# A change to a kernel

A Trainium2 kernel in raw Bass. Each change is traced through the code before it is run; then its result is given, and at the end why.

## The inputs

From the reference program:

~~~python
kernel_name = 'mk_flamingo_gated_d2_seqx_r8_2fed6c'
~~~

The reference program's inputs, by name, type and shape:

~~~text
x: float32 [8, 128, 256]
ctx_2048: float32 [8, 128, 256]
g_xattn: float32 [2]
g_ffn: float32 [2]
L0_xattn_ssm_kernel: float32 [16, 256]
L0_xattn_D: float32 [16]
L0_ffn_w_gate: float32 [256, 8]
L0_ffn_w_gate_up: float32 [8, 256, 256]
L0_ffn_w_down: float32 [8, 128, 256]
L0_ffn_w_sh_gate_up: float32 [256, 1024]
L0_ffn_w_sh_down: float32 [512, 256]
L1_ffn_w_router: float32 [256, 32]
L1_ffn_corr_bias: float32 [32]
L1_ffn_gate_w: float32 [32, 256, 176]
L1_ffn_up_w: float32 [32, 256, 176]
L1_ffn_down_w: float32 [32, 176, 256]
L1_ffn_sh_gate_w: float32 [256, 352]
L1_ffn_sh_up_w: float32 [256, 352]
L1_ffn_sh_down_w: float32 [352, 256]
~~~

## The kernel

This version passes the check below. Parts that the changes do not touch are left out, as marked.

~~~python
from contextlib import ExitStack
import numpy as np
import concourse.bass as bass
from concourse import mybir
from concourse.alu_op_type import AluOpType as ALU
F32 = mybir.dt.float32
F32R = mybir.dt.float32r
BF16 = mybir.dt.bfloat16
U32 = mybir.dt.uint32
ACT = mybir.ActivationFunctionType
AX = mybir.AxisListType
P = 128
B, S, D = 8, 128, 256
T = B * S
KT = D // P
HALF = 512
NHALF = T // HALF
HB = HALF // S
A_HEADS, A_HD = 16, 8
C_HEADS, C_HD = 16, 16
TH = P // C_HD
HQ = 4
NQ = C_HEADS // HQ
TOEP = 4
EPS = 1e-5
# ... lines 26 to 28 left out
EXPERTS = [8, 32]
TOPK = [2, 6]
GROUPS, GSIZE, TOPG = 8, 4, 4
HID = [128, 176]
SHARED = [4, 3]
ROUTED = [E * M // P for E, M in zip(EXPERTS, HID)]
NT = [s + r for s, r in zip(SHARED, ROUTED)]
CHUNK = 16
GU = 2 * KT * P
WCOLS = GU + D
def build(nc, a, out):
    with ExitStack() as ctx:
# ... lines 41 to 44 left out
        X = sb("X", [P, B, D])
        xh = sb("xh", [P, B, D])
        xT_hi = sb("xT_hi", [P, KT, T], F32R)
        xT_lo = sb("xT_lo", [P, KT, T], F32R)
        ident = sb("ident", [P, P])
        ident_bf = sb("ident_bf", [P, P], BF16)
        gates = sb("gates", [P, 4])
        tgates = sb("tgates", [P, 4])
        bnst = sb("bnst", [P, B, 6])
        mv = sb("mv", [P, B, 2])
        rstd = sb("rstd", [P, B])
        nt1 = sb("nt1", [P, B])
        nt2 = sb("nt2", [P, B])
        magic = sb("magic", [P, B], U32)
# ... lines 59 to 63 left out
        w_raw = sb("w_raw", [P, 2, WCOLS])
        bias1 = sb("bias1", [P, EXPERTS[1]])
        wr = [sb(f"wr{n}", [P, KT, EXPERTS[n]]) for n in range(2)]
        h_hi = [sb(f"h_hi{k}", [P, T], F32R) for k in range(2)]
        h_lo = [sb(f"h_lo{k}", [P, T], F32R) for k in range(2)]
        w_hi = [sb(f"w_hi{k}", [P, WCOLS], F32R) for k in range(2)]
        w_lo = [sb(f"w_lo{k}", [P, WCOLS], F32R) for k in range(2)]
        ARENA = 15 * 1024
        arena = sb("arena", [P, ARENA])
        at = [0]
# ... lines 74 to 88 left out
        at[0] = 0
        sg = take(T)
        hh = take(T)
        cb = [take(T) for _ in range(2)]
# ... lines 93 to 98 stand in the diff
        scan = [counts[:, n, :, :] for n in range(2)]
        ties, picked = counts[:, 2, :, 0:EXPERTS[1]], counts[:, 3, :, 0:EXPERTS[1]]
# ... lines 101 to 104 left out
        at[0] = 0
        Sm = [take(HQ, S) for _ in range(2)]
        Pm = [[take(HQ, S) for _ in range(NQ)] for _ in range(2)]
# ... lines 108 to 113 stand in the diff
        psum = ctx.enter_context(nc.psum_tensor("psum", [P, 8, HALF], F32))
        bank = [psum[:, k, :] for k in range(8)]
        in_x = [sem(f"in_x{h}") for h in range(NHALF)]
# ... lines 117 to 119 left out
        in_toep = [sem(f"in_toep{k}") for k in range(TOEP)]
        pool_const, pool_kbd0, pool_v1 = sem("pool_const"), sem("pool_kbd0"), sem("pool_v1")
        dve_step = sem("dve_step")
        act_gates = sem("act_gates")
        norm_ready = sem("norm_ready")
        xt_ready = sem("xt_ready")
        xt_out = sem("xt_out")
        xlo_ready = sem("xlo_ready")
        kv_ready, conv_done, prod_ready, conv_out = (sem(n) for n in
            ("kv_ready", "conv_done", "prod_ready", "conv_out"))
# ... lines 130 to 136 stand in the diff
        c_in = [[sem(f"c_in{n}_{k}") for k in range(2)] for n in range(2)]
        (xr_ready, q_T, q_out, s_ready, mx_ready, sm_ready, exp_done, pt_ready, pt_out, pv_ready, o_out) = (
            sem(n) for n in ("xr_ready", "q_T", "q_out", "s_ready", "mx_ready", "sm_ready", "exp_done",
                             "pt_ready", "pt_out", "pv_ready", "o_out"))
        c_stats = sem("c_stats")
        out_done = sem("out_done")
        comb_dram = [nc.dram_tensor("comb_rows0", (EXPERTS[0], T), F32, kind="Internal").ap(),
                     nc.dram_tensor("comb_rows1", (ROUTED[1] * P // CHUNK, T), F32, kind="Internal").ap()]
# ... lines 145 to 152 stand in the diff
            sp.dma_start(lag_rows[:, P:], a["lags"]).then_inc(in_lags, 16)
            sp.dma_start(skip[:], a["skip"].unsqueeze(1)).then_inc(in_lags, 16)
            sp.dma_start(kT, a["ctx_T_rev"]).then_inc(in_kT, 16)
            sp.wait_ge(lags_ready, 2)
            sp.dma_start(lag_dram, lag_rows[:]).then_inc(lags_out, 16)
            sp.wait_ge(lags_out, 16)
# ... lines 159 to 163 left out
            with sp.Fori(1, A_HEADS // TOEP) as i:
                for k in range(TOEP):
                    sp.wait_ge(conv_done, TOEP * i + (k + 1 - TOEP))
                    load_toep(TOEP * i + k, k)
            sp.wait_ge(pool_kbd0, 1)
            for h in range(TH):
                rows = slice(h * C_HD, (h + 1) * C_HD)
                for t in range(KT):
                    sp.dma_start(KBD[rows, :, t, h, :], a["ctx_T"][t, rows]).then_inc(in_kbd, 16)
# ... lines 173 to 179 stand in the diff
                        src = comb_dram[0][r].unsqueeze(0).broadcast_to([P, T])
                        sp.dma_start(cb[k], src).then_inc(c_in[n][k], 16)
                    else:
                        c = P // CHUNK
                        src = comb_dram[1][bass.ds(r * c, c), :].unsqueeze(1).broadcast_to([c, CHUNK, T])
                        sp.dma_start(cb[k], src).then_inc(c_in[n][k], 16)
# ... lines 186 to 201 left out
                with sp.Fori(0, routed_pairs[n] - 1) as i:
                    for k in range(2):
                        t = 2 * i + (SHARED[n] + k)
                        weights(t, (SHARED[n] + k) % 2)
# ... lines 206 to 212 stand in the diff
            for q in range(B // 2):
                sp.wait_ge(x_new, 8 + q + 1)
                sp.dma_start(out[2 * q:2 * q + 2].rearrange("b s d -> s b d"), X[:, 2 * q:2 * q + 2, :]).then_inc(out_done, 16)
            sp.wait_ge(out_done, 16 * (B // 2))
        @block.gpsimd
        def _(pool):
# ... lines 219 to 240 left out
            pool.affine_select(out=cmask[:], in_=cmask[:], compare_op=ALU.is_ge, fill=MASK,
                               base=0, pattern=[[0, HQ], [-1, S]], channel_multiplier=1).then_inc(pool_const, 1)
# ... lines 243 to 254 stand in the diff
                act.dma_start(wr[n][:], a[f"wr{n}"]).then_inc(in_small, 16)
            act.dma_start(bias1[:], a["bias1"].unsqueeze(0).broadcast_to([P, EXPERTS[1]])).then_inc(in_small, 16)
            act.dma_start(V[:], a["ctx_v"]).then_inc(in_V, 16)
            act.wait_ge(in_gates, 16)
            act.activation(tgates[:], gates[:], ACT.Tanh).then_inc(act_gates, 1)
# ... lines 260 to 304 stand in the diff
                for t in range(3, S0):
                    step(t, t % 2)
# ... lines 307 to 309 left out
                step(N - 2, N % 2)
                step(N - 1, (N - 1) % 2, last=True)
                for h in range(NHALF):
# ... lines 313 to 318 stand in the diff
                act.copy(qc[k], bank[6][:, 0:D].rearrange("p (t s) -> p t s", t=KT)).then_inc(q_out, 1)
            def exponentials(b, k, j):
                act.wait_ge(sm_ready, NQ * b + (j + 1))
                act.activation(Pm[k][j], Sm[j % 2], ACT.Exp, scale=C_HD ** -0.5).then_inc(exp_done, 1)
            def attend(b, k, last=False, ahead=True):
                for j in range(NQ):
                    act.wait_ge(pt_ready, NQ * b + (j + 1))
                    act.copy(PTs[j % 2], bank[4 + j % 2].rearrange("p (h s) -> p h s", h=HQ)).then_inc(pt_out, 1)
                    if not last:
                        exponentials(b + 1, 1 - k, j)
                    if j == 1 and ahead:
                        queries(b + 2, k)
# ... lines 331 to 334 left out
            attend(0, 0)
            with act.Fori(0, 2) as i:
# ... lines 337 to 342 stand in the diff
        @block.vector
        def _(dve):
            class Chain:
                def __init__(self):
                    self.n = 0
                def add(self, ins):
                    ins.then_inc(dve_step, 1)
                    self.n += 1
                def wait(self):
                    dve.wait_ge(dve_step, self.n)
                def link(self, ins):
                    self.add(ins)
                    self.wait()
# ... lines 356 to 376 stand in the diff
            q3 = qT.rearrange("p t (b s) -> p (t b) s", b=B)
            def weigh(h, k, first=False):
# ... lines 379 to 383 left out
                dve.tensor_tensor(prod[k], y, q, ALU.mult).then_inc(prod_ready, 1)
            def reduce(h, k):
                dve.wait_ge(prod_ready, h + 1)
                dve.tensor_reduce(oA[:, :, bass.ds(h * A_HD, A_HD)], prod[k], AX.X, ALU.add).then_inc(conv_out, 1)
            dve.memset(lag_rows[:, 0:P], 0.0).then_inc(lags_ready, 1)
            dve.wait_ge(in_lags, 32)
            dve.tensor_tensor(lag_rows[:, P:P + 1], lag_rows[:, P:P + 1], skip[:], ALU.add).then_inc(lags_ready, 1)
            for b in range(B):
# ... lines 392 to 400 stand in the diff
            reduce(0, 0)
            with dve.Fori(0, A_HEADS // 2 - 1) as i:
                for k in range(2):
# ... lines 404 to 420 stand in the diff
                chain.wait()
                kth = top8[:, :, K - 1:K].broadcast_to([P, B, E])
                above, tied = picked[:, :, 0:E], ties[:, :, 0:E]
                chain.add(dve.tensor_tensor(above, v, kth, ALU.is_gt))
                chain.add(dve.tensor_tensor(tied, v, kth, ALU.is_equal))
                chain.wait()
                chain.add(dve.tensor_reduce(rs[0], above, AX.X, ALU.add))
                cur, shift = 0, 1
                first = scan[0][:, :, 16:16 + E]
                chain.add(dve.tensor_copy(first, tied))
                chain.wait()
                chain.add(dve.tensor_scalar(rs[1], rs[0], -1.0, float(K), ALU.mult, ALU.add))
                while shift < E:
                    link(dve.tensor_tensor(scan[1 - cur][:, :, 16:16 + E], scan[cur][:, :, 16:16 + E],
                                           scan[cur][:, :, 16 - shift:16 - shift + E], ALU.add))
                    cur, shift = 1 - cur, 2 * shift
                link(dve.tensor_tensor(scan[1 - cur][:, :, 16:16 + E], scan[cur][:, :, 16:16 + E], over(rs[1], E), ALU.is_le))
# ... lines 438 to 444 stand in the diff
            def route0(q):
                E, K = EXPERTS[0], TOPK[0]
                e, p, sel, c = (rt[k][:, :, 0:E] for k in (1, 2, 3, 4))
# ... lines 448 to 456 left out
            def groups1(q):
                E = EXPERTS[1]
# ... lines 459 to 480 left out
                link(dve.tensor_tensor(s4, s4, over(gm, GSIZE), ALU.mult))
                link(dve.tensor_tensor(s4, s4, over(fill, GSIZE), ALU.add))
            def route1(q):
# ... lines 484 to 489 stand in the diff
                    dve.wait_ge(q["whi_gu"], t + 1)
                    dve.tensor_tensor(w_lo[k][:, :GU], w_raw[:, k, :GU], w_hi[k][:, :GU].bitcast(F32),
                                      ALU.subtract).then_inc(q["wlo_gu"], 1)
                def step(t, k, r=None, last=False):
                    if not last:
                        split_gu(t + 1, 1 - k)
                    dve.wait_ge(q["whi_d"], t + 1)
# ... lines 497 to 537 stand in the diff
                with dve.Fori(0, routed_pairs[n] - 1) as i:
                    for k in range(2):
# ... lines 540 to 556 stand in the diff
            def less_maximum(b, j, first=False):
                scores = bank[j].rearrange("p (h s) -> p h s", h=HQ)
                dve.wait_ge(s_ready, NQ * b + (j + 1))
                dve.tensor_reduce(mx[j % 2], scores, AX.X, ALU.max).then_inc(mx_ready, 1)
                dve.wait_ge(mx_ready, NQ * b + (j + 1))
                if not (first and j < 2):
                    dve.wait_ge(exp_done, NQ * b + (j - 1))
                dve.tensor_tensor(Sm[j % 2], scores, over(mx[j % 2], S), ALU.subtract).then_inc(sm_ready, 1)
            def add_heads(b):
# ... lines 566 to 569 left out
                dve.tensor_scalar(rC[1], rC[0], tgates[:, 1:2], None, ALU.mult).then_inc(o_out, 1)
                dve.wait_ge(o_out, 4 * b + 2)
                dve.tensor_tensor(oC, o[:, :, 0:C_HD], over(rC[1], C_HD), ALU.mult).then_inc(o_out, 1)
                dve.wait_ge(o_out, 4 * b + 3)
                xb = X[:, bass.ds(b, 1), :].rearrange("p o d -> p (o d)")
# ... lines 575 to 586 stand in the diff
                for j in range(NQ):
                    if not last:
# ... lines 589 to 618 stand in the diff
                pe.wait_ge(in_toep[slot], landed)
                if not first:
                    pe.wait_ge(prod_ready, h - 1)
                near, far = toep[slot][:, 0:P], toep[slot][:, P:D]
                kv0, kv1 = (kv[k][:, t * B:(t + 1) * B].rearrange("p b j i -> p (b j i)") for t in range(KT))
# ... lines 624 to 633 stand in the diff
                for k in range(TOEP):
                    convolve(TOEP * i + k, k, 16 * i + 16)
            pe.wait_ge(conv_out, A_HEADS)
            for q in range(B // 2):
                for b in (2 * q, 2 * q + 1):
                    for t in range(KT):
                        c = (b % 2) * D + t * P
                        mm = pe.transpose(bank[q][:, c:c + P], oA[:, t * B + b, :], ident[:])
# ... lines 642 to 688 stand in the diff
                down(1, 1)
                pe.wait_ge(q["comb_ready"], 1)
                pe.wait_ge(q["silu_done"], 5)
                pe.wait_ge(q["h_done"], 5)
                for h in range(NHALF):
                    for b in range(h * HB, (h + 1) * HB):
                        c = (b - h * HB) * S
                        mm = pe.transpose(bank[h][0:E, c:c + S], comb[:, b, 0:E], ident[:])
                    mm.then_inc(q["comb_T"], 1)
                pe.wait_ge(q["comb_copied"], 2)
                for t in range(3, S0):
                    gate_up(t, t % 2)
                    down(t - 1, (t - 1) % 2)
                with pe.Fori(0, routed_pairs[n] - 1) as i:
# ... lines 703 to 719 stand in the diff
                if not isinstance(b, int) or b > 0:
                    pe.wait_ge(q_out, b)
                for t in range(KT):
                    mm = pe.transpose(bank[6][:, t * S:(t + 1) * S], xr[k][:, t * P:(t + 1) * P], ident[:])
                mm.then_inc(q_T, 1)
# ... lines 725 to 731 stand in the diff
                pe.matmul(bank[j], qc[k][:, t, :], KBD[:, bass.ds(b, 1), t, h:h + HQ, :].rearrange("p o h s -> p (o h s)"),
                          start=False, stop=True).then_inc(s_ready, 1)
            def values(b, j, wait_out=True):
                pe.wait_ge(pt_out, NQ * b + (j + 1))
                if j == 0 and wait_out:
                    pe.wait_ge(o_out, 4 * b - 1)
                for h in range(HQ):
                    head = HQ * j + h
                    c = head * (C_HD + 1)
                    mm = pe.matmul(bank[7][:, c:c + C_HD + 1], PTs[j % 2][:, h, :],
# ... lines 742 to 744 left out
            def attend(b, k, first=False, last=False, ahead=True):
                for j in range(NQ):
                    if not last:
                        scores(b + 1, 1 - k, j)
                    pe.wait_ge(exp_done, NQ * b + (j + 1))
                    if not (first and j < 2):
                        pe.wait_ge(pt_out, NQ * b + (j - 1))
                    for h in range(HQ):
                        mm = pe.transpose(bank[4 + j % 2][:, h * S:(h + 1) * S], Pm[k][j][:, h, :], ident[:])
                    mm.then_inc(pt_ready, 1)
                    if j == 1 and ahead:
                        queries(b + 2, k)
                    if j > 0:
# ... lines 758 to 763 stand in the diff
            for b in range(2):
# ... lines 765 to 820 left out
~~~

## The check

Each version is built for the chip and then run in the instruction-level simulator with its race detector on. The run must end, and the outputs must be finite and agree with the reference within bounds. A version can fail by a data race, a semaphore race, a deadlock, NaN or inf, wrong values, a read of memory that it has not written, or a refusal by the build. The simulator fills memory that was never written with NaN and refuses most reads of bytes that still belong to an earlier tile.

## Change 1, to the kernel above

~~~diff
--- before.py
+++ after.py
@@ -93,6 +93,7 @@
         combT = take(T)
         yT = take(KT, T)
         xT = take(KT, T)
+        router_words = at[0]
         rt = [take(B, EXPERTS[1]) for _ in range(8)]
         half_words = take(5, B, 16 + EXPERTS[1]).rearrange("p n b e -> p (n b e)").bitcast(BF16)
         counts = half_words.rearrange("p (n b e) -> p n b e", n=10, b=B)
@@ -108,6 +109,7 @@
         PTs = [take(HQ, S) for _ in range(2)]
         qc = [take(KT, S) for _ in range(2)]
         xr = [take(D) for _ in range(2)]
+        at[0] = router_words
         mx = [take(HQ) for _ in range(2)]
         oC = take(C_HEADS, C_HD)
         rC = [take(C_HEADS) for _ in range(2)]
@@ -130,7 +132,7 @@
         oT_ready = sem("oT_ready")
         x_new = sem("x_new")
         names = ("logits", "logits_kept", "router_in", "router_act", "comb_ready", "comb_T", "comb_copied",
-                 "comb_out", "whi_gu", "whi_d", "wlo_gu", "wlo_d", "gu_done", "down_done", "silu_done",
+                 "comb_out", "whi_gu", "whi_d", "first_lo", "wlo_gu", "wlo_d", "gu_done", "down_done", "silu_done",
                  "sc_done", "h_done", "hhi_done", "hlo_done", "y_bank", "y_copied", "yT_ready", "x_full")
         L = [{name: sem(f"{name}{n}") for name in names} for n in range(2)]
         w_in = [[sem(f"w_in{n}_{k}") for k in range(2)] for n in range(2)]
@@ -145,8 +147,13 @@
         lag_dram = nc.dram_tensor("lag_rows_dram", (A_HEADS, P + D), F32, kind="Internal").ap()
         def over(ap, *shape):
             return ap.unsqueeze(len(ap.shape)).broadcast_to([*ap.shape, shape[0]])
-        XBANK = [[2, 3], [5, 6]]
+        XBANK = [[[5, 6], [7, 4]], [[2, 3], [5, 6]]]
+        LOGITS = [5, 4]
         routed_pairs = [ROUTED[n] // 2 for n in range(2)]
+        def turn(t, h):
+            return 2 * h + t + 1 if isinstance(t, int) and t < 2 else 2 * t + (h + 1)
+        def turn_before(t, h):
+            return turn(t - 1, h) if isinstance(t, int) else 2 * t + (h - 1)
         block = ctx.enter_context(nc.Block())
         @block.sync
         def _(sp):
@@ -173,7 +180,10 @@
             def expert_loads(n):
                 q, R = L[n], ROUTED[n]
                 def weights(t, k):
-                    sp.wait_ge(q["wlo_d"], t + 1)
+                    if isinstance(t, int) and t < 2:
+                        sp.wait_ge(q["first_lo"], 2 * t + 2)
+                    else:
+                        sp.wait_ge(q["wlo_d"], t - 1)
                     sp.dma_start(w_raw[:, k, :], a[f"w{n}"][t + 2]).then_inc(w_in[n][k], 16)
                 def combine(r, k):
                     if n == 0:
@@ -206,7 +216,7 @@
                         sp.wait_ge(q["sc_done"], 4 * i + 2 * (k + 1))
                         combine(2 * i + (k + 2), k)
             expert_loads(0)
-            sp.wait_ge(L[0]["wlo_d"], NT[0])
+            sp.wait_ge(L[0]["wlo_d"], NT[0] - 2)
             for k in range(2):
                 sp.dma_start(w_raw[:, k, :], a["w1"][k]).then_inc(w_in[1][k], 16)
             expert_loads(1)
@@ -243,12 +253,19 @@
             pool.memset(KBD[:], 0.0).then_inc(pool_kbd0, 1)
             pool.wait_ge(in_V, 16)
             pool.memset(V[:, :, :, C_HD:], 1.0).then_inc(pool_v1, 1)
+            for q in L:
+                for t in range(2):
+                    for cols, high in ((slice(0, GU), q["whi_gu"]), (slice(GU, WCOLS), q["whi_d"])):
+                        pool.wait_ge(high, t + 1)
+                        pool.tensor_tensor(w_lo[t][:, cols], w_raw[:, t, cols], w_hi[t][:, cols].bitcast(F32),
+                                           ALU.subtract).then_inc(q["first_lo"], 1)
         @block.scalar
         def _(act):
             for h in range(NHALF):
                 act.dma_start(X[:, h * HB:(h + 1) * HB, :],
                               a["x"][h * HB:(h + 1) * HB].rearrange("b s d -> s b d")).then_inc(in_x[h], 16)
             act.dma_start(gates[:], a["gates"].unsqueeze(0).broadcast_to([P, 4])).then_inc(in_gates, 16)
+            act.wait_ge(in_toep[1], 16)
             for k in range(2):
                 act.dma_start(w_raw[:, k, :], a["w0"][k]).then_inc(w_in[0][k], 16)
             for n in range(2):
@@ -260,45 +277,63 @@
             for n, (h, t) in enumerate((h, t) for h in range(2) for t in range(KT)):
                 act.wait_ge(xt_ready, n + 1)
                 act.copy(qT[:, t, h * HALF:(h + 1) * HALF], bank[2 * t + h]).then_inc(xt_out, 1)
+            def first_high(n):
+                for t in range(2):
+                    act.wait_ge(w_in[n][t], 16)
+                    act.copy(w_hi[t][:, :GU], w_raw[:, t, :GU]).then_inc(L[n]["whi_gu"], 1)
+                    act.copy(w_hi[t][:, GU:], w_raw[:, t, GU:]).then_inc(L[n]["whi_d"], 1)
             def experts(n, transposed):
                 q, S0, N = L[n], SHARED[n], NT[n]
                 def split_gu(t, k, landed=None):
                     act.wait_ge(w_in[n][k], 16 * (t // 2 + 1) if landed is None else landed)
-                    if not (isinstance(t, int) and t < 2):
-                        act.wait_ge(q["gu_done"], 2 * t - 2)
+                    act.wait_ge(q["gu_done"], turn(0, 1) if isinstance(t, int) and t == 2 else 2 * t - 2)
                     act.copy(w_hi[k][:, :GU], w_raw[:, k, :GU]).then_inc(q["whi_gu"], 1)
+                def silu(t, h):
+                    act.wait_ge(q["gu_done"], turn(t, h))
+                    act.activation(sg[:, h * HALF:(h + 1) * HALF], bank[2 * h], ACT.Silu).then_inc(q["silu_done"], 1)
+                def high(t, k, h):
+                    cols = slice(h * HALF, (h + 1) * HALF)
+                    act.wait_ge(q["h_done"], turn(t, h))
+                    act.copy(h_hi[k][:, cols], hh[:, cols]).then_inc(q["hhi_done"], 1)
                 def step(t, k, landed=None, last=False):
                     if not last:
                         split_gu(t + 1, 1 - k, landed)
-                    if not (isinstance(t, int) and t < 2):
-                        act.wait_ge(q["down_done"], t - 1)
+                    act.wait_ge(q["down_done"], t - 1)
                     act.copy(w_hi[k][:, GU:], w_raw[:, k, GU:]).then_inc(q["whi_d"], 1)
                     for h in range(NHALF):
-                        act.wait_ge(q["gu_done"], 2 * t + (h + 1))
-                        act.activation(sg[:, h * HALF:(h + 1) * HALF], bank[2 * h], ACT.Silu).then_inc(q["silu_done"], 1)
+                        silu(t, h)
                     for h in range(NHALF):
-                        cols = slice(h * HALF, (h + 1) * HALF)
-                        act.wait_ge(q["h_done"], 2 * t + (h + 1))
-                        act.copy(h_hi[k][:, cols], hh[:, cols]).then_inc(q["hhi_done"], 1)
-                split_gu(0, 0)
-                for h in range(NHALF):
-                    cols = slice(h * HALF, (h + 1) * HALF)
+                        high(t, k, h)
+                def x_high(h):
                     for t in range(KT):
                         act.wait_ge(xt_ready, 4 * transposed + KT * h + t + 1)
-                        act.copy(xT[:, t, cols], bank[XBANK[h][t]]).then_inc(q["x_full"], 1)
+                        act.copy(xT_hi[:, t, h * HALF:(h + 1) * HALF], bank[XBANK[n][h][t]]).then_inc(xt_out, 1)
+                def x_whole(h):
                     for t in range(KT):
-                        act.wait_ge(q["x_full"], KT * h + t + 1)
-                        act.copy(xT_hi[:, t, cols], xT[:, t, cols]).then_inc(xt_out, 1)
+                        act.wait_ge(xlo_ready, 4 * (transposed - 1) + KT * h + t + 1)
+                        act.copy(xT[:, t, h * HALF:(h + 1) * HALF], bank[XBANK[n][h][t]]).then_inc(q["x_full"], 1)
+                x_high(0)
+                x_whole(0)
+                silu(0, 0)
+                high(0, 0, 0)
+                silu(1, 0)
+                x_high(1)
+                x_whole(1)
+                high(1, 1, 0)
+                silu(0, 1)
+                high(0, 0, 1)
                 E = EXPERTS[n]
                 if n == 0:
                     act.wait_ge(q["router_in"], 1)
                     act.activation(rt[1][:, :, 0:E], rt[0][:, :, 0:E], ACT.Exp).then_inc(q["router_act"], 1)
                 else:
                     act.wait_ge(q["logits"], 1)
-                    act.activation(rt[1][:, :, 0:E], bank[4][:, 0:B * E].rearrange("p (b e) -> p b e", b=B),
+                    act.activation(rt[1][:, :, 0:E], bank[LOGITS[n]][:, 0:B * E].rearrange("p (b e) -> p b e", b=B),
                                    ACT.Sigmoid).then_inc(q["logits_kept"], 1)
-                for t in range(3):
-                    step(t, t % 2)
+                silu(1, 1)
+                high(1, 1, 1)
+                split_gu(2, 0)
+                step(2, 0)
                 for h in range(NHALF):
                     act.wait_ge(q["comb_T"], h + 1)
                     act.copy(combT[0:E, h * HALF:(h + 1) * HALF], bank[h][0:E, :]).then_inc(q["comb_copied"], 1)
@@ -313,6 +348,7 @@
                     for t in range(KT):
                         act.wait_ge(q["y_bank"], KT * h + t + 1)
                         act.copy(yT[:, t, h * HALF:(h + 1) * HALF], bank[4 + 2 * t + h]).then_inc(q["y_copied"], 1)
+            first_high(0)
             experts(0, 1)
             def queries(b, k):
                 act.wait_ge(q_T, b + 1)
@@ -337,6 +373,7 @@
                 for k in range(2):
                     attend(2 * i + (1 + k), (1 + k) % 2)
             attend(5, 1)
+            first_high(1)
             attend(6, 0, ahead=False)
             attend(7, 1, last=True, ahead=False)
             experts(1, 2)
@@ -356,21 +393,34 @@
             chain = Chain()
             link = chain.link
             link(dve.memset(magic[:], RSQRT_MAGIC + 1))
-            def statistics():
-                for b in range(B):
-                    chain.add(dve.bn_aggr(mv[:, b, :], bnst[:, b, :]))
+            STEPS = 13
+            def statistics_step(h, m):
+                half = slice(h * HB, (h + 1) * HB)
+                y, v, t = rstd[:, half], nt2[:, half], nt1[:, half]
                 chain.wait()
-                link(dve.tensor_scalar(nt2[:], mv[:, :, 1], EPS, None, ALU.add))
-                link(dve.tensor_scalar(nt1[:].bitcast(U32), nt2[:].bitcast(U32), 1, 0xFFFFFFFF,
-                                       ALU.logical_shift_right, ALU.bitwise_xor))
-                link(dve.tensor_tensor(rstd[:].bitcast(U32), nt1[:].bitcast(U32), magic[:], ALU.add))
-                for _ in range(3):
-                    link(dve.scalar_tensor_tensor(out=nt1[:], in0=rstd[:], scalar=-0.5, in1=rstd[:], op0=ALU.mult, op1=ALU.mult))
-                    link(dve.tensor_tensor(nt1[:], nt1[:], nt2[:], ALU.mult))
-                    link(dve.scalar_tensor_tensor(out=rstd[:], in0=nt1[:], scalar=1.5, in1=rstd[:], op0=ALU.add, op1=ALU.mult))
+                if m == 0:
+                    for b in range(h * HB, (h + 1) * HB):
+                        chain.add(dve.bn_aggr(mv[:, b, :], bnst[:, b, :]))
+                elif m == 1:
+                    chain.add(dve.tensor_scalar(v, mv[:, half, 1], EPS, None, ALU.add))
+                elif m == 2:
+                    chain.add(dve.tensor_scalar(t.bitcast(U32), v.bitcast(U32), 1, 0xFFFFFFFF,
+                                                ALU.logical_shift_right, ALU.bitwise_xor))
+                elif m == 3:
+                    chain.add(dve.tensor_tensor(y.bitcast(U32), t.bitcast(U32), magic[:, half], ALU.add))
+                elif m % 3 == 1:
+                    chain.add(dve.scalar_tensor_tensor(out=t, in0=y, scalar=-0.5, in1=y, op0=ALU.mult, op1=ALU.mult))
+                elif m % 3 == 2:
+                    chain.add(dve.tensor_tensor(t, t, v, ALU.mult))
+                else:
+                    chain.add(dve.scalar_tensor_tensor(out=y, in0=t, scalar=1.5, in1=y, op0=ALU.add, op1=ALU.mult))
+            def statistics(h, first=0, last=STEPS):
+                for m in range(first, last):
+                    statistics_step(h, m)
             def batch_statistics(b):
                 chain.add(dve.bn_stats(bnst[:, b, :], X[:, b, :]))
             def norm_rows(b0, b1):
+                chain.wait()
                 for b in range(b0, b1):
                     dve.tensor_scalar(xh[:, b, :], X[:, b, :], mv[:, b, 0:1], rstd[:, b:b + 1],
                                       ALU.subtract, ALU.mult).then_inc(norm_ready, 1)
@@ -392,9 +442,9 @@
                 if b % HB == 0:
                     dve.wait_ge(in_x[b // HB], 16)
                 batch_statistics(b)
-            chain.wait()
-            statistics()
-            norm_rows(0, B)
+                if b % HB == HB - 1:
+                    statistics(b // HB)
+                    norm_rows(b + 1 - HB, b + 1)
             dve.wait_ge(xt_out, 4)
             for k in range(2):
                 weigh(k, k, first=True)
@@ -404,17 +454,15 @@
                     weigh(2 * i + (2 + k), k)
                     reduce(2 * i + (1 + k), 1 - k)
             reduce(A_HEADS - 1, 1)
-            def add_banks(ready, gate, before):
-                for q in range(B // 2):
-                    dve.wait_ge(ready, q + 1)
-                    rows = X[:, 2 * q:2 * q + 2, :].rearrange("p b d -> p (b d)")
-                    dve.scalar_tensor_tensor(out=rows, in0=bank[q], scalar=tgates[:, gate:gate + 1], in1=rows,
-                                             op0=ALU.mult, op1=ALU.add).then_inc(x_new, 1)
-                    if before < 8:
-                        dve.wait_ge(x_new, before + q + 1)
-                        for b in (2 * q, 2 * q + 1):
-                            batch_statistics(b)
-                chain.wait()
+            def add_pair(q, ready, gate, before):
+                dve.wait_ge(ready, q + 1)
+                rows = X[:, 2 * q:2 * q + 2, :].rearrange("p b d -> p (b d)")
+                dve.scalar_tensor_tensor(out=rows, in0=bank[q], scalar=tgates[:, gate:gate + 1], in1=rows,
+                                         op0=ALU.mult, op1=ALU.add).then_inc(x_new, 1)
+                if before < 8:
+                    dve.wait_ge(x_new, before + q + 1)
+                    for b in (2 * q, 2 * q + 1):
+                        batch_statistics(b)
             def top_mask(v, E, K, sel):
                 for b in range(B):
                     chain.add(dve.max(out=top8[:, b, :], in_=v[:, b, :]))
@@ -438,7 +486,7 @@
                 link(dve.tensor_tensor(tied, tied, scan[1 - cur][:, :, 16:16 + E], ALU.mult))
                 link(dve.tensor_tensor(sel, above, tied, ALU.add))
             def softmax_in(q, E):
-                logits = bank[4][:, 0:B * E].rearrange("p (b e) -> p b e", b=B)
+                logits = bank[LOGITS[0]][:, 0:B * E].rearrange("p (b e) -> p b e", b=B)
                 dve.wait_ge(q["logits"], 1)
                 link(dve.tensor_reduce(rs[0], logits, AX.X, ALU.max))
                 dve.tensor_tensor(rt[0][:, :, 0:E], logits, over(rs[0], E), ALU.subtract).then_inc(q["router_in"], 1)
@@ -484,6 +532,31 @@
                 score, sfc, sel = rt[1], rt[2], rt[3]
                 top_mask(sfc, EXPERTS[1], TOPK[1], sel)
                 dve.tensor_tensor(comb, score, sel, ALU.mult).then_inc(q["comb_ready"], 1)
+            def low(n, transposed, h):
+                for t in range(KT):
+                    cols = slice(h * HALF, (h + 1) * HALF)
+                    dve.wait_ge(xt_out, 4 * transposed + KT * h + t + 1)
+                    dve.tensor_tensor(xT_lo[:, t, cols], bank[XBANK[n][h][t]], xT_hi[:, t, cols].bitcast(F32),
+                                      ALU.subtract).then_inc(xlo_ready, 1)
+            def hidden(n, t, h, r=None):
+                q, cols = L[n], slice(h * HALF, (h + 1) * HALF)
+                dve.wait_ge(q["silu_done"], turn(t, h))
+                if not isinstance(t, int) or t > 0:
+                    dve.wait_ge(q["hlo_done"], turn_before(t, h))
+                if r is None:
+                    dve.tensor_tensor(hh[:, cols], sg[:, cols], bank[2 * h + 1], ALU.mult).then_inc(q["h_done"], 1)
+                else:
+                    index, slot, landed = r
+                    if h == 0:
+                        dve.wait_ge(c_in[n][slot], landed)
+                    dve.tensor_tensor(hh[:, cols], sg[:, cols], cb[slot][:, cols], ALU.mult).then_inc(q["sc_done"], 1)
+                    dve.wait_ge(q["sc_done"], 2 * index + (h + 1))
+                    dve.tensor_tensor(hh[:, cols], hh[:, cols], bank[2 * h + 1], ALU.mult).then_inc(q["h_done"], 1)
+            def hidden_low(n, t, k, h):
+                q, cols = L[n], slice(h * HALF, (h + 1) * HALF)
+                dve.wait_ge(q["hhi_done"], turn(t, h))
+                dve.tensor_tensor(h_lo[k][:, cols], hh[:, cols], h_hi[k][:, cols].bitcast(F32),
+                                  ALU.subtract).then_inc(q["hlo_done"], 1)
             def experts(n, transposed):
                 q, S0, N = L[n], SHARED[n], NT[n]
                 def split_gu(t, k):
@@ -497,41 +570,22 @@
                     dve.tensor_tensor(w_lo[k][:, GU:], w_raw[:, k, GU:], w_hi[k][:, GU:].bitcast(F32),
                                       ALU.subtract).then_inc(q["wlo_d"], 1)
                     for h in range(NHALF):
-                        cols = slice(h * HALF, (h + 1) * HALF)
-                        dve.wait_ge(q["silu_done"], 2 * t + (h + 1))
-                        if not isinstance(t, int) or t > 0:
-                            dve.wait_ge(q["hlo_done"], 2 * t + (h - 1))
-                        if r is None:
-                            dve.tensor_tensor(hh[:, cols], sg[:, cols], bank[2 * h + 1], ALU.mult).then_inc(q["h_done"], 1)
-                        else:
-                            index, slot, landed = r
-                            if h == 0:
-                                dve.wait_ge(c_in[n][slot], landed)
-                            dve.tensor_tensor(hh[:, cols], sg[:, cols], cb[slot][:, cols], ALU.mult).then_inc(q["sc_done"], 1)
-                            dve.wait_ge(q["sc_done"], 2 * index + (h + 1))
-                            dve.tensor_tensor(hh[:, cols], hh[:, cols], bank[2 * h + 1], ALU.mult).then_inc(q["h_done"], 1)
+                        hidden(n, t, h, r)
                     for h in range(NHALF):
-                        cols = slice(h * HALF, (h + 1) * HALF)
-                        dve.wait_ge(q["hhi_done"], 2 * t + (h + 1))
-                        dve.tensor_tensor(h_lo[k][:, cols], hh[:, cols], h_hi[k][:, cols].bitcast(F32),
-                                          ALU.subtract).then_inc(q["hlo_done"], 1)
-                def low(h):
-                    for t in range(KT):
-                        cols = slice(h * HALF, (h + 1) * HALF)
-                        dve.wait_ge(xt_out, 4 * transposed + KT * h + t + 1)
-                        dve.tensor_tensor(xT_lo[:, t, cols], xT[:, t, cols], xT_hi[:, t, cols].bitcast(F32),
-                                          ALU.subtract).then_inc(xlo_ready, 1)
-                statistics()
-                norm_rows(0, 6)
-                low(0)
-                norm_rows(6, B)
-                low(1)
+                        hidden_low(n, t, k, h)
+                hidden_low(n, 0, 0, 0)
+                low(n, transposed, 1)
+                hidden(n, 1, 0)
+                hidden_low(n, 1, 1, 0)
+                hidden(n, 0, 1)
+                hidden_low(n, 0, 0, 1)
                 if n == 0:
                     softmax_in(q, EXPERTS[0])
                 else:
                     groups1(q)
-                step(0, 0)
-                step(1, 1)
+                hidden(n, 1, 1)
+                hidden_low(n, 1, 1, 1)
+                split_gu(2, 0)
                 (route0 if n == 0 else route1)(q)
                 for t in range(2, S0):
                     step(t, t % 2)
@@ -540,17 +594,22 @@
                         step(2 * i + (S0 + k), (S0 + k) % 2, (2 * i + k, k, 16 * i + 16))
                 for k in range(2):
                     step(N - 2 + k, (N + k) % 2, (ROUTED[n] - 2 + k, k, 16 * routed_pairs[n]), last=k == 1)
-            def split_first(n):
-                dve.wait_ge(L[n]["whi_gu"], 1)
-                dve.tensor_tensor(w_lo[0][:, :GU], w_raw[:, 0, :GU], w_hi[0][:, :GU].bitcast(F32),
-                                  ALU.subtract).then_inc(L[n]["wlo_gu"], 1)
-            split_first(0)
-            for c in counts[:, 0, :, 0:16], counts[:, 1, :, 0:16]:
-                chain.add(dve.memset(c, 0.0))
+            def clear_counts():
+                for c in counts[:, 0, :, 0:16], counts[:, 1, :, 0:16]:
+                    chain.add(dve.memset(c, 0.0))
+            clear_counts()
             dve.wait_ge(act_gates, 1)
-            add_banks(oT_ready, 0, 0)
+            add_pair(0, oT_ready, 0, 0)
+            add_pair(1, oT_ready, 0, 0)
+            statistics(0)
+            norm_rows(0, HB)
+            add_pair(2, oT_ready, 0, 0)
+            low(0, 1, 0)
+            add_pair(3, oT_ready, 0, 0)
+            statistics(1)
+            norm_rows(HB, B)
+            hidden(0, 0, 0)
             experts(0, 1)
-            add_banks(L[0]["yT_ready"], 2, 4)
             def normed(b, k):
                 dve.tensor_scalar(xr[k], X[:, bass.ds(b, 1), :].rearrange("p o d -> p (o d)"), mv[:, bass.ds(b, 1), 0:1].rearrange("p o c -> p (o c)"), rstd[:, bass.ds(b, 1)],
                                   ALU.subtract, ALU.mult).then_inc(xr_ready, 1)
@@ -575,12 +634,18 @@
                 dve.tensor_tensor(xb, xb, oC.rearrange("p h c -> p (h c)"), ALU.add).then_inc(o_out, 1)
                 dve.wait_ge(o_out, 4 * b + 4)
                 dve.bn_stats(bnst[:, bass.ds(b, 1), :].rearrange("p o c -> p (o c)"), xb).then_inc(c_stats, 1)
-            statistics()
+            y0 = L[0]["yT_ready"]
+            add_pair(0, y0, 2, 4)
+            add_pair(1, y0, 2, 4)
+            statistics(0)
+            chain.wait()
             for b in range(2):
                 normed(b, b)
-            for j in range(NQ):
-                less_maximum(0, j, first=True)
-            def attend(b, k, first=False, last=False, ahead=True):
+            for q in range(2):
+                add_pair(2 + q, y0, 2, 4)
+                for j in (2 * q, 2 * q + 1):
+                    less_maximum(0, j, first=True)
+            def attend(b, k, first=False, last=False, ahead=True, half=None, steps=()):
                 if ahead:
                     dve.wait_ge(q_out, b + 1)
                     normed(b + 2, k)
@@ -589,30 +654,38 @@
                         less_maximum(b + 1, j)
                     if j == 0 and not first:
                         add_heads(b - 1)
-            attend(0, 0, first=True)
+                    for m in steps[j * len(steps) // NQ:(j + 1) * len(steps) // NQ]:
+                        statistics_step(half, m)
+            attend(0, 0, first=True, half=1, steps=range(STEPS))
+            chain.wait()
             with dve.Fori(0, 2) as i:
                 for k in range(2):
                     attend(2 * i + (1 + k), (1 + k) % 2)
-            attend(5, 1)
-            attend(6, 0, ahead=False)
+            dve.wait_ge(c_stats, HB)
+            attend(5, 1, half=0, steps=range(7))
+            attend(6, 0, ahead=False, half=0, steps=range(7, STEPS))
+            norm_rows(0, HB)
+            clear_counts()
             attend(7, 1, last=True, ahead=False)
-            split_first(1)
-            for c in counts[:, 0, :, 0:16], counts[:, 1, :, 0:16]:
-                chain.add(dve.memset(c, 0.0))
+            low(1, 2, 0)
             add_heads(7)
             dve.wait_ge(c_stats, B)
+            statistics(1, 0, 5)
+            hidden(1, 0, 0)
+            statistics(1, 5)
+            norm_rows(HB, B)
             experts(1, 2)
-            add_banks(L[1]["yT_ready"], 3, 8)
+            for q in range(B // 2):
+                add_pair(q, L[1]["yT_ready"], 3, 8)
         @block.tensor
         def _(pe):
-            def transpose_norm(n, banks):
-                for h in range(NHALF):
-                    for t in range(KT):
-                        for b in range(h * HB, (h + 1) * HB):
-                            pe.wait_ge(norm_ready, B * n + b + 1)
-                            c = (b - h * HB) * S
-                            mm = pe.transpose(bank[banks[h][t]][:, c:c + S], xh[:, b, t * P:(t + 1) * P], ident[:])
-                        mm.then_inc(xt_ready, 1)
+            def transpose_norm(n, h, banks):
+                for t in range(KT):
+                    for b in range(h * HB, (h + 1) * HB):
+                        pe.wait_ge(norm_ready, B * n + b + 1)
+                        c = (b - h * HB) * S
+                        mm = pe.transpose(bank[banks[t]][:, c:c + S], xh[:, b, t * P:(t + 1) * P], ident[:])
+                    mm.then_inc(xt_ready, 1)
             def convolve(h, slot, landed, first=False):
                 k = slot % 2
                 pe.wait_ge(kv_ready, h + 1)
@@ -624,10 +697,11 @@
                 pe.matmul(bank[4 + 2 * k], near, kv0, start=True, stop=True)
                 pe.matmul(bank[5 + 2 * k], far, kv0, start=True, stop=False)
                 pe.matmul(bank[5 + 2 * k], near, kv1, start=False, stop=True).then_inc(conv_done, 1)
-            for k in range(2):
-                convolve(k, k, 16, first=True)
+            convolve(0, 0, 16, first=True)
             pe.wait_ge(pool_const, 2)
-            transpose_norm(0, [[0, 2], [1, 3]])
+            for h in range(NHALF):
+                transpose_norm(0, h, [h, 2 + h])
+            convolve(1, 1, 16, first=True)
             for k in range(2, TOEP):
                 convolve(k, k, 16)
             with pe.Fori(1, A_HEADS // TOEP) as i:
@@ -642,47 +716,64 @@
                 mm.then_inc(oT_ready, 1)
             def experts(n, norm, transposed):
                 q, S0, N, E = L[n], SHARED[n], NT[n], EXPERTS[n]
-                transpose_norm(norm, XBANK)
-                def gate_up(t, k, first=False):
-                    pe.wait_ge(q["wlo_gu"], t + 1)
+                def gate_up_half(t, k, h):
+                    x = slice(h * HALF, (h + 1) * HALF)
+                    for g in range(2):
+                        m = 0
+                        for c in range(KT):
+                            w = slice((g * KT + c) * P, (g * KT + c + 1) * P)
+                            for wp, xp in ((w_hi[k], xT_hi), (w_hi[k], xT_lo), (w_lo[k], xT_hi)):
+                                mm = pe.matmul(bank[2 * h + g], wp[:, w], xp[:, c, x], start=m == 0, stop=m == 3 * KT - 1)
+                                m += 1
+                    mm.then_inc(q["gu_done"], 1)
+                def left(t, h):
+                    pe.wait_ge(q["silu_done"], turn_before(t, h))
+                    pe.wait_ge(q["h_done"], turn_before(t, h))
+                def gate_up(t, k):
+                    pe.wait_ge(q["wlo_gu"], t - 1)
                     for h in range(NHALF):
-                        if first:
-                            pe.wait_ge(xlo_ready, 4 * (transposed - 1) + KT * (h + 1))
-                        else:
-                            pe.wait_ge(q["silu_done"], 2 * t + (h - 1))
-                            pe.wait_ge(q["h_done"], 2 * t + (h - 1))
-                        x = slice(h * HALF, (h + 1) * HALF)
-                        for g in range(2):
-                            m = 0
-                            for c in range(KT):
-                                w = slice((g * KT + c) * P, (g * KT + c + 1) * P)
-                                for wp, xp in ((w_hi[k], xT_hi), (w_hi[k], xT_lo), (w_lo[k], xT_hi)):
-                                    mm = pe.matmul(bank[2 * h + g], wp[:, w], xp[:, c, x], start=m == 0, stop=m == 3 * KT - 1)
-                                    m += 1
-                        mm.then_inc(q["gu_done"], 1)
-                def down(t, k, first=False, last=False):
-                    pe.wait_ge(q["wlo_d"], t + 1)
+                        left(t, h)
+                        gate_up_half(t, k, h)
+                def down_half(t, k, h, first=False, last=False):
+                    pe.wait_ge(q["hlo_done"], turn(t, h))
+                    x = slice(h * HALF, (h + 1) * HALF)
+                    for c in range(KT):
+                        w = slice(GU + c * P, GU + (c + 1) * P)
+                        for m, (wp, hp) in enumerate(((w_hi[k], h_hi[k]), (w_hi[k], h_lo[k]), (w_lo[k], h_hi[k]))):
+                            mm = pe.matmul(bank[4 + 2 * c + h], wp[:, w], hp[:, x], start=first and m == 0,
+                                           stop=last and m == 2, skip_group_check=True)
+                        if last:
+                            mm.then_inc(q["y_bank"], 1)
+                    return mm
+                def down(t, k, first=False):
+                    if isinstance(t, int) and t < 2:
+                        pe.wait_ge(q["first_lo"], 2 * t + 2)
+                    else:
+                        pe.wait_ge(q["wlo_d"], t - 1)
                     for h in range(NHALF):
-                        pe.wait_ge(q["hlo_done"], 2 * t + (h + 1))
-                        x = slice(h * HALF, (h + 1) * HALF)
+                        mm = down_half(t, k, h, first)
+                    mm.then_inc(q["down_done"], 1)
+                def logits(h):
+                    pe.wait_ge(q["x_full"], KT * (h + 1))
+                    for b in range(h * HB, (h + 1) * HB):
                         for c in range(KT):
-                            w = slice(GU + c * P, GU + (c + 1) * P)
-                            for m, (wp, hp) in enumerate(((w_hi[k], h_hi[k]), (w_hi[k], h_lo[k]), (w_lo[k], h_hi[k]))):
-                                mm = pe.matmul(bank[4 + 2 * c + h], wp[:, w], hp[:, x], start=first and m == 0,
-                                               stop=last and m == 2, skip_group_check=True)
-                            if last:
-                                mm.then_inc(q["y_bank"], 1)
-                    if not last:
-                        mm.then_inc(q["down_done"], 1)
+                            mm = pe.matmul(bank[LOGITS[n]][:, b * E:(b + 1) * E], xT[:, c, b * S:(b + 1) * S], wr[n][:, c, :],
+                                           start=c == 0, stop=c == KT - 1)
+                    return mm
+                pe.wait_ge(q["first_lo"], 1)
+                pe.wait_ge(xlo_ready, 4 * (transposed - 1) + KT)
+                gate_up_half(0, 0, 0)
                 pe.wait_ge(in_small, 48)
-                for b in range(B):
-                    pe.wait_ge(q["x_full"], KT * (b // HB + 1))
-                    for c in range(KT):
-                        mm = pe.matmul(bank[4][:, b * E:(b + 1) * E], xT[:, c, b * S:(b + 1) * S], wr[n][:, c, :],
-                                       start=c == 0, stop=c == KT - 1)
-                mm.then_inc(q["logits"], 1)
-                gate_up(0, 0, first=True)
-                gate_up(1, 1)
+                logits(0)
+                pe.wait_ge(q["first_lo"], 3)
+                left(1, 0)
+                gate_up_half(1, 1, 0)
+                transpose_norm(norm, 1, XBANK[n][1])
+                pe.wait_ge(xlo_ready, 4 * transposed)
+                gate_up_half(0, 0, 1)
+                logits(1).then_inc(q["logits"], 1)
+                left(1, 1)
+                gate_up_half(1, 1, 1)
                 pe.wait_ge(q["router_in" if n == 0 else "logits_kept"], 1)
                 down(0, 0, first=True)
                 gate_up(2, 0)
@@ -703,17 +794,25 @@
                     for k in range(2):
                         gate_up(2 * i + (S0 + k), (S0 + k) % 2)
                         down(2 * i + (S0 + k - 1), (S0 + k - 1) % 2)
-                for t in range(N - 2, N):
-                    gate_up(t, t % 2)
-                    down(t - 1, (t - 1) % 2)
-                down(N - 1, (N - 1) % 2, last=True)
-                for p in range(B // 2):
-                    pe.wait_ge(q["y_copied"], KT * (2 * p // HB + 1))
-                    for b in (2 * p, 2 * p + 1):
-                        for t in range(KT):
-                            c = (b % 2) * D + t * P
-                            mm = pe.transpose(bank[p][:, c:c + P], yT[:, t, b * S:(b + 1) * S], ident[:])
-                    mm.then_inc(q["yT_ready"], 1)
+                def to_rows(h):
+                    pe.wait_ge(q["y_copied"], KT * (h + 1))
+                    for p in range(h * HB // 2, (h + 1) * HB // 2):
+                        for b in (2 * p, 2 * p + 1):
+                            for t in range(KT):
+                                c = (b % 2) * D + t * P
+                                mm = pe.transpose(bank[p][:, c:c + P], yT[:, t, b * S:(b + 1) * S], ident[:])
+                        mm.then_inc(q["yT_ready"], 1)
+                gate_up(N - 2, N % 2)
+                down(N - 3, (N - 3) % 2)
+                gate_up(N - 1, (N - 1) % 2)
+                pe.wait_ge(q["wlo_d"], N - 2)
+                for h in range(NHALF):
+                    down_half(N - 2, N % 2, h)
+                    if h == 1:
+                        to_rows(0)
+                    down_half(N - 1, (N - 1) % 2, h, last=True)
+                to_rows(1)
+            transpose_norm(1, 0, XBANK[0][0])
             experts(0, 1, 1)
             def queries(b, k):
                 pe.wait_ge(xr_ready, b + 1)
@@ -725,7 +824,9 @@
             def scores(b, k, j, first=False):
                 if j == 0:
                     pe.wait_ge(q_out, b + 1)
-                if not first:
+                if first:
+                    pe.wait_ge(x_new, 4 + j + 1)
+                else:
                     pe.wait_ge(sm_ready, NQ * b + (j + 1 - NQ))
                 t, h = j // (NQ // KT), HQ * (j % (NQ // KT))
                 pe.matmul(bank[j], ident_bf[:], cmask[:].rearrange("p h s -> p (h s)"), start=True, stop=False)
@@ -758,6 +859,8 @@
                         values(b, j - 1, wait_out=not first)
                     elif not first:
                         values(b - 1, NQ - 1)
+                    if last and j == 2:
+                        transpose_norm(2, 0, XBANK[1][0])
             pe.wait_ge(pool_v1, 1)
             pe.wait_ge(pool_const, 6)
             pe.wait_ge(in_kbd, 16 * TH * KT)
~~~

### Trace

1. Hunks in order.
- Arena: `mx`, `oC`, `rC` now start at `router_words`.
- Semaphores: new `first_lo`. `XBANK` becomes per layer, `LOGITS = [5, 4]`, and `turn`/`turn_before` are added.
- SP: `weights` waits on `first_lo` for t < 2, else `wlo_d >= t - 1`. The layer-1 preload waits for `NT[0] - 2`.
- Pool: four subtractions per layer into `w_lo`.
- Act: a wait on `in_toep[1]`, `first_high`, and a half-by-half expert start.
- DVE: statistics per half, `add_pair`, `low` reading PSUM, `hidden`/`hidden_low`, and an interleaved start and end of attention.
- PE: transposes per half, gate/up per half, `to_rows(0)` inside the last down projection, `scores(first)` waiting on `x_new`, and `transpose_norm(2, 0, ...)` in the last attend.

2. Arena words, taking `take` as a bump allocator.
- Expert view: `sg` 0-1024, `hh` 1024-2048, `cb` 2048-4096, `combT` 4096-5120, `yT` 5120-7168, `xT` 7168-9216. `rt` then starts at 9216 and `counts` at 11264.
- Attention view: `Sm` 0-1024, `Pm` 1024-5120, `PTs` 5120-6144, `qc` 6144-6656, `xr` 6656-7168. `mx`, `oC`, `rC` now sit at 9216-9512.
- The move keeps `xT` free of attention buffers, so layer 1's early `x_whole(0)` meets none of them. No total grows.

3. Does the new order of half tiles match the counts? `turn` gives (0,0)=1, (1,0)=2, (0,1)=3, (1,1)=4. PE issues `gate_up_half` in that order, and act's `silu` and `high` and DVE's `hidden` and `hidden_low` follow it. For t=2, `turn` is 5 and 6, and `turn_before(2, h)` is 2 and 4, the last uses of each half of `hh`. In the loop, `2 * t + (h - 1)` at t=4 is 7, which equals `turn(3, 0)`. The counts agree.

4. Are the weight splits ordered? Pool raises `first_lo` to 1 (t=0 gate/up), 2 (t=0 down), 3, 4. SP reloads `w_raw[0]` at 2 and `w_raw[1]` at 4, after act's copy (pool waited for it) and pool's read. `wlo_gu` and `wlo_d` now count from t=2, so `t - 1` is right: t=2 waits for 1. Act's `split_gu(2)` waits `gu_done >= 3`, which covers both halves of t=0. `NT[0] - 2` is the last `wlo_d` of layer 0. Pool's operands are all SBUF, so the Trainium skill's ban on GPSIMD in PSUM is not touched. Closed.

5. Does act's `in_toep[1] >= 16` stall the start? That load depends on the lag rows, and the x and gate DMAs are issued before the wait. SP's second load into the slot follows a `conv_done` that PE raises after its own wait on the first, so only the first load supplies the first 16. Closed as far as printed; lines 159 to 163 are left out.

6. Layer-0 PSUM. Norm half 0 goes to banks 5 and 6 after `conv_out >= 16`. `gate_up_half(0, 0, 0)` uses banks 0 and 1 after `xlo_ready >= 2`, and `low(0, 1, 0)` follows `add_pair(0)` and `add_pair(1)` on DVE. Half 1 uses banks 2 and 3 after `xlo_ready >= 4`, behind `add_pair(3)`. Logits reuse bank 5 after `x_full >= 2`, by which time act has read it and DVE's `low` has too. `down(0)` opens banks 4 to 7 after `router_in`. No collision.

7. Layer-1 start. `transpose_norm(2, 0, [2, 3])` waits for `norm_ready >= 17`, which `norm_rows(0, HB)` raises after `attend(6)`, hence after the last `less_maximum(7, j)` read banks 2 and 3. DVE's `low(1, 2, 0)` waits `xt_out >= 9`. Act gives it after its attend 7, which needs only PE's attend. `add_heads(7)` is not needed for that, so no cycle appears. `statistics` on half 0 begins after `c_stats >= 4`, while `normed(7)` uses half 1. `hidden(1, 0, 0)` writes words 1024-1536, which are `Pm[0][0]` of b=6 and already read. Closed.

8. The end of layer 0: in which order does PE read `yT`? For h=1 it runs `down_half(N - 2, ..., 1)`, then `to_rows(0)`, then `down_half(N - 1, ..., 1, last=True)`, and only then `to_rows(1)`. `to_rows(0)` raises `yT_ready` to 2 from `y_copied >= 2`, so columns 512-1023 of `yT` are not needed for it. Act writes those columns later, with `act.copy(yT[:, t, h * HALF:(h + 1) * HALF], ...)` at h=1 after `y_bank` 3 and 4. PE reads them in `to_rows(1)` after `y_copied >= 4`, raising `yT_ready` to 3 and 4.

9. What does DVE do meanwhile? `add_pair(0, y0, 2, 4)` waits for 1, and `add_pair(1, y0, 2, 4)` waits for 2. Then `statistics(0)`, `chain.wait()`, and `for b in range(2): normed(b, b)`. The first wait for `yT_ready >= 3` is in `add_pair(2, ...)`, after both `normed` calls. `normed` writes `xr[k]` with no wait of its own; the chain counts only DVE's own steps.

10. Do the bytes meet? `yT` starts at 5120, so its t=1 row is 6144-7168 and columns 512-1023 of it are words 6656-7168. `xr[0]` is 6656-6912 and `xr[1]` is 6912-7168. They coincide exactly with batches 4 to 7 of the second feature tile of `yT`. In the old order all four `add_banks` waits, up to `yT_ready >= 4`, preceded `normed`. That protection went with the removed call.

11. Could another edge order them? DVE's latest knowledge from PE is `yT_ready >= 2`, raised before PE's last down half. From act it knows `hhi_done` of the last tile and, through `yT_ready >= 2`, the h=0 `yT` copies, which precede the h=1 copies. Act's and PE's later steps wait on `y_bank` and `y_copied`, not on DVE's `xr_ready`. So DVE's write of `xr` is unordered with act's write and PE's read of the same words. If DVE writes first, act overwrites `xr` before PE's `queries(0)`; if between, `yT` is spoiled. The Trainium skill's overview says engines run in parallel and synchronize only through semaphores, and no semaphore stands here.

12. The neighbours of that place. `qc` at 6144-6656 is the half of `yT` already read by `to_rows(0)`, and act writes it after its own copies. `less_maximum(0, j)` writes `Sm` over a dead `sg`. `scores(first)` waits `x_new >= 4 + j + 1`, matching DVE's reads of banks 0 to 3. Only `xr` fails.

13. The new counts, banks and splits hold. The one fault is `normed(0, 0)` and `normed(1, 1)` writing `xr` over the second half of `yT` while act and PE may still be using it. It is unordered on every schedule, so the race detector should report it before wrong values are compared. Forecast: a data race.

Verdict before the run: it fails with a data race (chance of passing: 4 in 100).

### Result

The version failed with a data race.

~~~text
RaceCondition: Single-core race (core 0)
WRITE(arena) without proper synchronization with prior op READ(arena) which is PE instruction #562, but this WRITE is only synchronized with PE instructions through #554.
Prior Instruction I-2602 :  PE Matmult out=[dt.float32@psum_set+1152:[[4096, 128], [1, 128]]] in=[dt.float32@ident_set:[[128, 128], [1, 128]], dt.float32@arena_set+6656:[[15360, 128], [1, 128]]] start_tensor_calc=True stop_tensor_calc=True is_transpose=True tile_size=(128, 128) tile_position=(0, 0) 
Current Instruction I-1351 : DVE TensorScalarPtr wait:S[dve_step]>=129 out=[dt.float32@arena_set+6656:[[15360, 128], [1, 256]]] in=[dt.float32@X_set:[[2048, 128], [1, 256]], dt.float32@mv_set:[[16, 128], [1, 1]], dt.float32@rstd_set:[[8, 128], [1, 1]]] op0=AluOpType.subtract reverse0=False op1=AluOpType.mult reverse1=False apply_transpose=False is_tensor_scalar_addr=False is_scalar_tensor_tensor=False is_tensor_tensor_scan=False negate_second_output=False  update:S[xr_ready]++1
~~~

## Trying a fix

Steps 9 to 11 found this. PE #562 reads arena word 6656, batch 4 of `yT`'s second tile, into bank 2 in `to_rows(1)`; DVE's `normed(0, 0)` writes 6656-6912 knowing PE only through #554. A repair must separate or order them; moving `xr` to the router words keeps the early `normed` calls.

~~~diff
--- before.py
+++ after.py
@@ -109,6 +109,6 @@
         PTs = [take(HQ, S) for _ in range(2)]
         qc = [take(KT, S) for _ in range(2)]
+        at[0] = router_words
         xr = [take(D) for _ in range(2)]
-        at[0] = router_words
         mx = [take(HQ) for _ in range(2)]
         oC = take(C_HEADS, C_HD)
~~~

`xr` takes words 9216-9728, and `mx`, `oC`, `rC` end at 10024, below `counts` at 11264 and clear of `yT` and `xT`. These words hold `rt[0]` to `rt[3]`, idle during attention: layer 0 routing precedes `yT_ready`, and layer 1's sigmoid waits for `logits`, after PE's last `queries`. No total grows. The risk is an unprinted use of those words, or a second race hidden in the new handovers. Chance of passing: 87 in 100.

The patched version passed the check.

With `xr` at words 9216 to 9728 the check reports no race and the values agree; the patched version was not run on a chip. The patch cures the fault: it removes the shared words, adds no wait and gives up no part of the change. A DVE wait for `yT_ready` 4 before the two `normed` calls should, by the code, also mend it (not run), but would give up their overlap with PE's last down half.

## Why change 1 failed

The rule, from the Trainium skill's overview, is that engines synchronize only through semaphores and unsynced access to the same memory is a real hazard. In the starting kernel the same `normed` came after `add_banks(L[0]["yT_ready"], 2, 4)`, whose last wait covered all of PE's reads of `yT`. In the changed kernel both `normed` calls come before the waits for 3 and 4, so a chip could read a spoiled `yT`, or lose `xr` to act's later copy (not run).

The trace in hindsight. The forecast was right. Steps 8 to 11 decided it and hold: PE's order at the end of layer 0, the wait for 2, and the overlap. The message names the PE read in `to_rows(1)`; act's unordered write of the same words, also claimed in step 11, is not named, and rests on the code. Step 2 took `take` as a bump allocator though its definition is left out; the offset in the message fits that. Step 5 leaned on lines left out, and said so. The doubts closed in steps 3 to 7 and 12 are supported by the patched version, which keeps those lines apart from the place of `xr`, `mx`, `oC` and `rC`, and passed; no run tested any of those hunks alone.

To carry over. When a change splits one run of waits so that a write starts after an early part of it, check which shared arena words the later waits, now behind the write, protected, word range against word range, for each buffer that overlays another.
